# A change to a kernel

A Trainium2 kernel in raw Bass. Each change is traced through the code before it is run; then its result is given, and at the end why.

## The inputs

The reference program's inputs, by name, type and shape:

~~~text
L0_attn_x: float32 [16, 512, 128]
L0_attn_Wq: float32 [128, 512]
L0_attn_Wk: float32 [128, 512]
L0_attn_Wv: float32 [128, 512]
L0_attn_Wo: float32 [512, 128]
L0_ffn_w1_w: float32 [512, 128]
L0_ffn_w1_s: float32 [512]
L0_ffn_w2_w: float32 [512, 128]
L0_ffn_w2_s: float32 [512]
L0_ffn_h1_w: float32 [512, 512]
L0_ffn_h1_s: float32 [512]
L0_ffn_h2_w: float32 [512, 512]
L0_ffn_h2_s: float32 [512]
L0_ffn_w3_w: float32 [128, 512]
L0_ffn_w3_s: float32 [128]
~~~

## The kernel

This version passes the check below.

~~~python
from contextlib import ExitStack
import numpy as np
import concourse.bass as bass
from concourse import mybir
B, T, D = 16, 512, 128
H, DK = 16, 32
HID = 512
DECAY = 0.99
EPS = 1e-5
P = 128
NG = H // 4
NC = T // P
ITEMS = NG * NC
NU = NG * (NC - 1)
NM = HID // P
F32 = mybir.dt.float32
F32R = mybir.dt.float32r
ALU = mybir.AluOpType
ACT = mybir.ActivationFunctionType
NEWTON = 1
ROOT_STEPS = 2 + 5 * NEWTON
LOAD, LN1, XT, PROJ = -16, -15, -10, -8
LOAD_RES, WO, LN2A, LN2B, XT2, W12, H1, H2, W3, LN3 = 8, 19, 20, 21, 22, 23, 25, 29, 33, 34
FIRST_LOOPED, END_LOOPED = 3, B - 1
FIRST, END = -1, B + 2
def fills(slot):
    out = []
    for kind, off in (("w3", W3), ("wo", WO), ("xt2", XT2), ("xt", XT)):
        if off % ITEMS == slot:
            out.append((kind, 0, off))
    for kind, off in (("h1", H1), ("h2", H2)):
        for m in range(NM):
            if (off + m) % ITEMS == slot:
                out.append((kind, m, off + m))
    for m in range(NM):
        if (W12 + m // 2) % ITEMS == slot:
            out += [("gate", m, W12 + m // 2), ("up", m, W12 + m // 2)]
    for g in range(NG):
        off = PROJ + 4 * g
        for n, use in enumerate([("left", 2 * g), ("left", 2 * g + 1), ("kv", 2 * g), ("kv", 2 * g + 1)]):
            if (off + n // 2) % ITEMS == slot:
                out.append((*use, off + n // 2))
    return out
def mid_fills(slot):
    return fills(slot)[:(len(fills(slot)) + 1) // 2]
def end_fills(slot):
    return fills(slot)[(len(fills(slot)) + 1) // 2:]
RING = [(s, *use) for s in range(ITEMS) for use in fills(s)]
assert len(RING) % 2 == 0
def constants():
    k = DECAY ** -np.arange(T, dtype=np.float64)
    r, t = np.arange(P)[:, None], np.arange(P)[None, :]
    tri = (r <= t).astype(np.float64)
    p_mask = np.stack([tri / k[c * P:(c + 1) * P][None, :] for c in range(NC)], 1)
    d_mask = tri * (DECAY ** (t - r).astype(np.float64) - 1.0)
    quad = np.arange(P) // DK
    right_scale = np.where((quad % 2 == 1)[:, None], k[None, :], 1.0)
    tok_kappa = k.reshape(NC, P).T
    eps_t = EPS * k.reshape(NC, P).T ** 4
    sk = np.zeros((P, 2, 2, DK))
    e = np.zeros((P, 2, DK))
    for row in range(P):
        h, part = quad[row] // 2, quad[row] % 2
        sk[row, h] = 1.0 if part == 0 else 0.0
        if part:
            sk[row, h, 0] = -1.0
        e[row, h] = 1.0
    out = {"c_tri": tri, "c_pmask": p_mask.reshape(P, NC * P), "c_dmask": d_mask,
           "c_rscale": right_scale, "c_kappa": tok_kappa, "c_eps": eps_t,
           "c_kappa1": np.stack([tok_kappa, np.ones((P, NC))], 2).reshape(P, -1),
           "c_small": np.tile(np.repeat([-0.5, 1.5, EPS, 1.0], NC), (P, 1)),
           "c_sk": sk.reshape(P, -1), "c_e": e.reshape(P, -1), "c_id": np.eye(P)}
    return {n: np.ascontiguousarray(a.astype(np.float32)) for n, a in out.items()}
def build(nc, x, w_left, w_kv, w_o, w_1, w_2, h_1, h_2, w_3, f_1, f_2, f_h1, f_h2, f_3, tables, out):
    with ExitStack() as ctx:
        def sb(name, shape, dt=F32):
            return ctx.enter_context(nc.sbuf_tensor(name, shape, dt))
        def bank(name):
            return ctx.enter_context(nc.psum_tensor(name, [P, 512], F32))
        def sem(name):
            return ctx.enter_context(nc.semaphore(name))
        def halves(name, n):
            return sb(name + "_hi", [P, n], F32R), sb(name + "_lo", [P, n], F32R)
        wl, wkv = halves("wl", 8 * P), halves("wkv", 2 * 512)
        w1, w2 = halves("w1", HID), halves("w2", HID)
        wh1, wh2 = halves("wh1", NM * HID), halves("wh2", NM * HID)
        wo = sb("wo", [P, NG, D])
        w3 = sb("w3", [P, NM, D])
        sc1, sc2, sch1, sch2 = (sb(n, [P, NM]) for n in ("sc1", "sc2", "sch1", "sch2"))
        tri, dmask = sb("tri", [P, P]), sb("dmask", [P, P])
        pmask = sb("pmask", [P, NC, P])
        rscale = sb("rscale", [P, T])
        kappa, eps_t = sb("kappa", [P, NC]), sb("eps_t", [P, NC])
        kappa1 = sb("kappa1", [P, NC, 2])
        skmask = sb("skmask", [P, 2, 2 * DK])
        emask = sb("emask", [P, 2, DK])
        ident = sb("ident", [P, P])
        small, held = sb("small", [P, 4, NC]), sb("held", [P, 1])
        xin, x2 = sb("xin", [P, NC, D]), sb("x2", [P, NC, D])
        xn2 = sb("xn2", [P, NC, D])
        stats, mv = sb("stats", [P, 4, NC, 6]), sb("mv", [P, 4, NC, 2])
        rstd, newton = sb("rstd", [P, 4, NC]), sb("newton", [P, 4, NC])
        xt, xt2 = halves("xt", T), halves("xt2", T)
        left, right = sb("left", [P, NG, 2, T]), sb("right", [P, NG, 2, T])
        kn, vn = sb("kn", [P, NG, NC, P]), sb("vn", [P, NG, NC, P])
        kk = sb("kk", [P, 2, 4, 2, DK])
        pm, dm, wt = sb("pm", [P, 2, 4, P]), sb("dm", [P, 2, 4, P]), sb("wt", [P, 2, 4, P])
        skbd = sb("skbd", [P, 2, 2, 2 * DK])
        ebd = sb("ebd", [P, 2, 2, DK])
        qpn = sb("qpn", [P, 2, 2, P])
        ot = sb("ot", [P, NG, T])
        silu = sb("silu", [P, HID])
        pre = sb("pre", [P, 2, T])
        hid, gel = halves("hid", NM * T), halves("gel", NM * T)
        gel2 = sb("gel2", [P, NM, T])
        outt = gel2[:, 0, :].rearrange("p (c d) -> p c d", c=NC)
        ps_aw = ctx.enter_context(nc.psum_tensor("ps_aw", [P, 2, 512], F32))
        ps_x, ps_o = bank("ps_x"), bank("ps_o")
        ps_sk, ps_e = bank("ps_sk"), bank("ps_e")
        ps_f = [bank("ps_f0"), bank("ps_f1")]
        aw_v = ps_aw[:].rearrange("p k (w r t) -> p w r k t", w=2, r=2)
        a_v, w_v = aw_v[:, 0], aw_v[:, 1]
        x_v = ps_x[:, 0:2 * P].rearrange("p (r t) -> p r t", r=2)
        t_v = ps_o[:, P:3 * P].rearrange("p (r t) -> p r t", r=2)
        sk_v = ps_sk[:, 0:4 * DK].rearrange("p (r f) -> p r f", r=2)
        e_v = ps_e[:, 0:2 * DK].rearrange("p (r f) -> p r f", r=2)
        f_v = [b[:].rearrange("p (c d) -> p c d", c=4) for b in ps_f]
        s_const, s_hi, s_split, s_w3s = sem("const_loaded"), sem("weights_hi"), sem("weights_split"), sem("w3_scaled")
        s_x, s_xr, s_out = sem("x_loaded"), sem("xres_loaded"), sem("out_stored")
        s_ln = [sem(f"ln{i}_step") for i in range(4)]
        s_xt, s_xhi, s_xlo = sem("xt_ready"), sem("xt_hi"), sem("xt_lo")
        s_xt2, s_x2hi, s_x2lo = sem("xt2_ready"), sem("xt2_hi"), sem("xt2_lo")
        s_left, s_kv = sem("left_ready"), sem("kv_ready")
        s_leftc, s_rightc, s_kn, s_vn = sem("left_copied"), sem("right_copied"), sem("k_copied"), sem("v_copied")
        s_kk = sem("kappa_k")
        s_a, s_m = sem("scores_ready"), sem("scores_masked")
        s_xr_, s_p, s_d = sem("pd_ready"), sem("p_copied"), sem("d_copied")
        s_sk, s_skbd = sem("sk_ready"), sem("sk_spread")
        s_t, s_qpn = sem("qp_turned"), sem("qp_copied")
        s_w, s_wt = sem("weights_ready"), sem("weights_masked")
        s_o, s_ot = sem("o_ready"), sem("o_copied")
        s_e, s_ebd = sem("e_ready"), sem("e_spread")
        s_y, s_x2 = sem("y_ready"), sem("x2_added")
        s_gate, s_up, s_silu, s_h = sem("gate_ready"), sem("up_ready"), sem("silu_done"), sem("h_done")
        s_hhi, s_hlo = sem("pre_hi"), sem("pre_lo")
        s_h1, s_g1, s_h2, s_g2 = sem("h1_ready"), sem("gelu1_done"), sem("h2_ready"), sem("gelu2_done")
        s_w3, s_fin = sem("w3_ready"), sem("out_added")
        s_q = sem("q_copied")
        s_yc, s_w3c = sem("y_copied"), sem("w3_copied")
        s_root = [sem(f"ln{i}_root_step") for i in range(4)]
        def count(bb, per, index):
            return bb * per + (index + 1)
        def due(n):
            return not isinstance(n, int) or n > 0
        def has(it, off):
            return not isinstance(it, int) or 0 <= it - off // ITEMS < B
        def batch(it, off):
            return it - off // ITEMS
        def items(it, slot, lag):
            j = slot - lag
            bb = it if j >= 0 else it - 1
            if isinstance(bb, int) and not 0 <= bb < B:
                return None
            j %= ITEMS
            return bb, j, j // NC, j % NC
        def runs(eng, body):
            for it in range(FIRST, FIRST_LOOPED):
                body(it)
            with eng.Fori(FIRST_LOOPED, END_LOOPED) as it:
                body(it)
            for it in range(END_LOOPED, END):
                body(it)
        def freed_by(kind, n):
            return {
                "xt": [(s_xhi, 1, 0), (s_xlo, 1, 0)],
                "xt2": [(s_x2hi, 1, 0), (s_x2lo, 1, 0)],
                "left": [(s_leftc, 8, n)],
                "kv": [(s_kn, 8, n), (s_vn, 8, n)],
                "wo": [(s_yc, 1, 0)], "w3": [(s_w3c, 1, 0)],
                "gate": [(s_silu, 4, n)], "up": [(s_h, 4, n)],
                "h1": [(s_g1, 4, n)], "h2": [(s_g2, 4, n)],
            }[kind]
        def ring_place(kind, n):
            return next(i for i, u in enumerate(RING) if u[1:3] == (kind, n))
        def fill_bank(kind, n):
            return ring_place(kind, n) % 2
        def wait_bank_free(pe, it, kind, n):
            i = ring_place(kind, n)
            for back in range(2, 3 * len(RING), 2):
                turn, at = divmod(i - back, len(RING))
                _, pkind, pn, poff = RING[at]
                pit = it + turn
                if isinstance(pit, int) and not 0 <= pit - poff // ITEMS < B:
                    if pit < FIRST:
                        return
                    continue
                for s, per, index in freed_by(pkind, pn):
                    pe.wait_ge(s, count(batch(pit, poff), per, index))
                return
        NCONST = 11 + 4 + 3
        block = ctx.enter_context(nc.Block())
        def flat(tile):
            return tile.rearrange("p a b -> p (a b)")
        ffn_stage = [gel2[:, i, :] for i in range(NM)] + [ot[:, i, :] for i in range(NG)] + [pre[:, i, :] for i in range(2)]
        parts = [(w_1, w1), (w_2, w2)] + [(src[:, k * HID:(k + 1) * HID], [x_[:, k * HID:(k + 1) * HID] for x_ in pair])
                                          for src, pair in ((h_1, wh1), (h_2, wh2)) for k in range(NM)]
        raw = [(w_left, flat(left[:, 2]), wl), (w_kv, flat(left[:, 3]), wkv)] + [
            (src, stage, pair) for (src, pair), stage in zip(parts, ffn_stage)]
        raw3 = right[:, 3, 0, :].rearrange("p (m d) -> p m d", m=NM)
        row3 = right[:, 3, 1, 0:D]
        NRAW = len(raw)
        s_raw = [sem(f"raw_weights{n}_loaded") for n in range(NRAW)]
        @block.sync
        def _(sp):
            consts = [(tri[:], "c_tri"), (dmask[:], "c_dmask"), (pmask[:].rearrange("p c t -> p (c t)"), "c_pmask"),
                      (rscale[:], "c_rscale"), (kappa[:], "c_kappa"), (eps_t[:], "c_eps"),
                      (skmask[:].rearrange("p a b -> p (a b)"), "c_sk"), (emask[:].rearrange("p a b -> p (a b)"), "c_e"),
                      (ident[:], "c_id"), (small[:].rearrange("p a b -> p (a b)"), "c_small"),
                      (kappa1[:].rearrange("p a b -> p (a b)"), "c_kappa1")]
            def load(it):
                if has(it, LOAD):
                    bb = batch(it, LOAD)
                    if due(seen := count(bb, 1, -1)):
                        sp.wait_ge(s_xt, seen)
                    sp.dma_start(xin[:], x[bb].rearrange("(c p) d -> p c d", p=P)).then_inc(s_x, 16)
            def body(it):
                for slot in range(ITEMS):
                    if slot == LOAD % ITEMS and it is not FIRST:
                        load(it)
                    if slot == LOAD_RES % ITEMS and has(it, LOAD_RES):
                        bb = batch(it, LOAD_RES)
                        if due(seen := count(bb, 1, -1)):
                            sp.wait_ge(s_xt2, seen)
                        sp.dma_start(xn2[:], x[bb].rearrange("(c p) d -> p c d", p=P)).then_inc(s_xr, 16)
                    if slot == LN3 % ITEMS and has(it, LN3):
                        bb = batch(it, LN3)
                        sp.wait_ge(s_fin, count(bb, 1, 0))
                        sp.dma_start(out[bb].rearrange("(c p) d -> p c d", p=P), outt).then_inc(s_out, 16)
            load(FIRST)
            for n, (src, stage, _) in enumerate(raw[:2]):
                sp.dma_start(stage, src).then_inc(s_raw[n], 16)
            for n, (dst, name) in enumerate(consts):
                sp.dma_start(dst, tables[name]).then_inc(s_const, 16)
            for dst, src in ((sc1, f_1), (sc2, f_2), (sch1, f_h1), (sch2, f_h2)):
                sp.dma_start(dst[:], src).then_inc(s_const, 16)
            sp.dma_start(wo[:], w_o.rearrange("(g p) d -> p g d", p=P)).then_inc(s_const, 16)
            sp.dma_start(raw3, w_3.rearrange("(m p) d -> p m d", p=P)).then_inc(s_const, 16)
            sp.dma_start(row3, f_3).then_inc(s_const, 16)
            for n, (src, stage, _) in enumerate(raw[2:], 2):
                sp.dma_start(stage, src).then_inc(s_raw[n], 16)
            runs(sp, body)
            sp.wait_ge(s_out, 16 * B)
        @block.tensor
        def _(pe):
            mm = nc.tensor.matmul
            def three(dst, lo_hi_l, lo_hi_r, start=True, stop=True):
                (lh, ll), (rh, rl) = lo_hi_l, lo_hi_r
                mm(dst, ll, rh, start=start, stop=False)
                mm(dst, lh, rl, start=False, stop=False)
                return mm(dst, lh, rh, start=False, stop=stop)
            def scores(bb, j, g, c):
                n = count(bb, ITEMS, j)
                if c == 0:
                    pe.wait_ge(s_leftc, count(bb, 8, 2 * g + 1))
                    pe.wait_ge(s_rightc, count(bb, 8, 2 * g + 1))
                if due(seen := n - 1):
                    pe.wait_ge(s_m, seen)
                if due(seen := n - 3):
                    pe.wait_ge(s_wt, seen)
                for h in range(4):
                    r, q = h // 2, 64 * (h % 2) + DK
                    m = mm(a_v[:, r, h % 2, :], left[q:q + DK, g, r, c * P:(c + 1) * P],
                           right[q:q + DK, g, r, c * P:(c + 1) * P], start=True, stop=True)
                m.then_inc(s_a, 1)
            def pd(bb, j, g, c):
                n, b2 = count(bb, ITEMS, j), j % 2
                if c == 0:
                    pe.wait_ge(s_kn, count(bb, 8, 2 * g + 1))
                else:
                    if due(seen := count(bb, NU, 3 * g + c - 1)):
                        pe.wait_ge(s_skbd, seen)
                pe.wait_ge(s_m, n)
                if due(seen := n - 1):
                    pe.wait_ge(s_p, seen)
                if due(seen := n - 1):
                    pe.wait_ge(s_d, seen)
                for r in range(2):
                    if c:
                        mm(x_v[:, r, :], skbd[:, r].rearrange("p a b -> p (a b)"), right[:, g, r, c * P:(c + 1) * P],
                           start=True, stop=False, skip_group_check=True)
                    for part, src in ((0, dm), (1, pm)):
                        for hh in range(2):
                            q, h = 64 * hh + DK * part, 2 * r + hh
                            m = mm(x_v[q:q + DK, r, :], kn[:, g, c, h * DK:(h + 1) * DK], src[:, b2, h, :],
                                   start=(c == 0), stop=True, skip_group_check=True)
                m.then_inc(s_xr_, 1)
            def update_sk(bb, j, g, c):
                u = 3 * g + c
                pe.wait_ge(s_kk, count(bb, NU, u))
                if due(seen := count(bb, NU, u - 1)):
                    pe.wait_ge(s_skbd, seen)
                for r in range(2):
                    for hh in range(2):
                        h, q = 2 * r + hh, 64 * hh
                        kh = kn[:, g, c, h * DK:(h + 1) * DK]
                        mm(sk_v[q:q + DK, r, :], kh, kk[:, u % 2, h].rearrange("p a b -> p (a b)"),
                           start=(c == 0 and r == 0), stop=True, skip_group_check=True)
                        m = mm(sk_v[q + DK:q + 2 * DK, r, 0:DK], kh, kh, start=(c == 0 and r == 0), stop=True,
                               skip_group_check=True)
                m.then_inc(s_sk, 1)
            def turn_qp(bb, j, g, c):
                u = 3 * g + c
                pe.wait_ge(s_p, count(bb, ITEMS, j))
                if due(seen := count(bb, NU, u - 1)):
                    pe.wait_ge(s_qpn, seen)
                if due(seen := count(bb, ITEMS, j) - 2):
                    pe.wait_ge(s_ot, seen)
                for r in range(2):
                    m = nc.tensor.transpose(t_v[:, r, :], left[:, g, r, c * P:(c + 1) * P], ident[:])
                m.then_inc(s_t, 1)
            def weights(bb, j, g, c, newest):
                n = count(bb, ITEMS, j)
                if newest:
                    pe.wait_ge(s_m, count(newest[0], ITEMS, newest[1]))
                pe.wait_ge(s_p, n)
                pe.wait_ge(s_d, n)
                if due(seen := n - 1):
                    pe.wait_ge(s_wt, seen)
                for h in range(4):
                    r, q = h // 2, 64 * (h % 2)
                    m = mm(w_v[:, r, h % 2, :], left[q:q + 64, g, r, c * P:(c + 1) * P],
                           right[q:q + 64, g, r, c * P:(c + 1) * P], start=True, stop=True)
                m.then_inc(s_w, 1)
            def outputs(bb, j, g, c):
                n, b2 = count(bb, ITEMS, j), j % 2
                if c == 0:
                    pe.wait_ge(s_vn, count(bb, 8, 2 * g + 1))
                else:
                    if due(seen := count(bb, NU, 3 * g + c - 1)):
                        pe.wait_ge(s_ebd, seen)
                pe.wait_ge(s_wt, n)
                if due(seen := n - 1):
                    pe.wait_ge(s_ot, seen)
                if c:
                    for r in range(2):
                        mm(ps_o[64 * r:64 * r + 64, 0:P], ebd[:, r].rearrange("p a b -> p (a b)"),
                           right[:, g, r, c * P:(c + 1) * P], start=True, stop=False, skip_group_check=True)
                for h in range(4):
                    m = mm(ps_o[DK * h:DK * h + DK, 0:P], vn[:, g, c, h * DK:(h + 1) * DK], wt[:, b2, h, :],
                           start=(c == 0), stop=True, skip_group_check=True)
                m.then_inc(s_o, 1)
            def update_e(bb, j, g, c):
                u = 3 * g + c
                pe.wait_ge(s_qpn, count(bb, NU, u))
                if due(seen := count(bb, NU, u - 1)):
                    pe.wait_ge(s_ebd, seen)
                for r in range(2):
                    for hh in range(2):
                        h = 2 * r + hh
                        m = mm(e_v[64 * hh:64 * hh + 64, r, :], qpn[:, u % 2, r, 64 * hh:64 * hh + 64],
                               vn[:, g, c, h * DK:(h + 1) * DK], start=(c == 0 and r == 0), stop=True,
                               skip_group_check=True)
                m.then_inc(s_e, 1)
            def cols(pair, a, b):
                return pair[0][:, a:b], pair[1][:, a:b]
            def fill(it, kind, n, off):
                bb = batch(it, off)
                wait_bank_free(pe, it, kind, n)
                f = fill_bank(kind, n)
                dst = ps_f[f]
                if kind in ("xt", "xt2"):
                    src, s, t = (xin, s_ln[0], s_xt) if kind == "xt" else (xn2, s_ln[2], s_xt2)
                    pe.wait_ge(s, count(bb, 3, 2))
                    for c in range(NC):
                        m = nc.tensor.transpose(f_v[f][:, c, :], src[:, c, :], ident[:])
                    m.then_inc(t, 1)
                elif kind == "left":
                    pe.wait_ge(s_xlo, count(bb, 1, 0))
                    three(dst[:], cols(wl, n * P, (n + 1) * P), (xt[0][:], xt[1][:])).then_inc(s_left, 1)
                elif kind == "kv":
                    pe.wait_ge(s_xlo, count(bb, 1, 0))
                    g = n // 2
                    for i in range(2):
                        c = 2 * (n % 2) + i
                        m = three(dst[:, 256 * i:256 * i + 256], cols(xt, c * P, (c + 1) * P), cols(wkv, 256 * g, 256 * g + 256))
                    m.then_inc(s_kv, 1)
                elif kind == "wo":
                    if due(seen := count(bb, ITEMS, ITEMS - 1)):
                        pe.wait_ge(s_ot, seen)
                    for c in range(NC):
                        for g in range(NG):
                            m = mm(f_v[f][:, c, :], ot[:, g, c * P:(c + 1) * P], wo[:, g, :], start=(g == 0), stop=(g == NG - 1))
                    m.then_inc(s_y, 1)
                elif kind in ("gate", "up"):
                    pe.wait_ge(s_x2lo, count(bb, 1, 0))
                    w, s = (w1, s_gate) if kind == "gate" else (w2, s_up)
                    if isinstance(bb, int) and bb == 0 and n == 0:
                        pe.wait_ge(s_split, NRAW)
                        pe.wait_ge(s_w3s, 1)
                    three(dst[:], cols(w, n * P, (n + 1) * P), (xt2[0][:], xt2[1][:])).then_inc(s, 1)
                elif kind in ("h1", "h2"):
                    w, src, s = (wh1, hid, s_h1) if kind == "h1" else (wh2, gel, s_h2)
                    for k in range(NM):
                        if n == 0:
                            pe.wait_ge(s_hlo, count(bb, 8, k + (4 if kind == "h2" else 0)))
                        m = three(dst[:], cols(w, k * HID + n * P, k * HID + (n + 1) * P), cols(src, k * T, (k + 1) * T),
                                  start=(k == 0), stop=(k == NM - 1))
                    m.then_inc(s, 1)
                elif kind == "w3":
                    pe.wait_ge(s_g2, count(bb, 4, 3))
                    for c in range(NC):
                        for k in range(NM):
                            m = mm(f_v[f][:, c, :], gel2[:, k, c * P:(c + 1) * P], w3[:, k, :], start=(k == 0), stop=(k == NM - 1))
                    m.then_inc(s_w3, 1)
            def body(it):
                for slot in range(ITEMS):
                    i0, i1, i2, i3 = (items(it, slot, lag) for lag in range(4))
                    if i0:
                        scores(*i0)
                    if i1:
                        pd(*i1)
                        if i1[3] < NC - 1:
                            update_sk(*i1)
                    if i2 and i2[3] < NC - 1:
                        turn_qp(*i2)
                    for kind, n, off in mid_fills(slot):
                        if has(it, off):
                            fill(it, kind, n, off)
                    if i2:
                        weights(*i2, i0)
                    if i3:
                        if i2 and i2[3] < NC - 1:
                            pe.wait_ge(s_qpn, count(i2[0], NU, 3 * i2[2] + i2[3]))
                        outputs(*i3)
                        if i3[3] < NC - 1:
                            update_e(*i3)
                    for kind, n, off in end_fills(slot):
                        if has(it, off):
                            fill(it, kind, n, off)
            pe.wait_ge(s_const, 16 * NCONST)
            pe.wait_ge(s_split, 2)
            runs(pe, body)
        @block.scalar
        def _(act):
            fn = nc.scalar.activation
            def body(it):
                for slot in range(ITEMS):
                    i1, i2, i3 = (items(it, slot, lag) for lag in (1, 2, 3))
                    if i1:
                        bb, j, g, c = i1
                        act.wait_ge(s_xr_, count(bb, ITEMS, j))
                        for hh in range(2):
                            q = 64 * hh + DK
                            m = fn(left[q:q + DK, g, :, c * P:(c + 1) * P], x_v[q:q + DK, :, :], ACT.Copy)
                        m.then_inc(s_p, 1)
                        for hh in range(2):
                            q = 64 * hh
                            m = fn(right[q:q + DK, g, :, c * P:(c + 1) * P], x_v[q:q + DK, :, :], ACT.Copy)
                        m.then_inc(s_d, 1)
                    if i2 and i2[3] < NC - 1:
                        bb, j, g, c = i2
                        u = 3 * g + c
                        act.wait_ge(s_t, count(bb, NU, u))
                        if due(seen := count(bb, NU, u - 2)):
                            act.wait_ge(s_e, seen)
                        fn(qpn[:, u % 2], t_v[:, :, :], ACT.Copy).then_inc(s_qpn, 1)
                    for kind, n, off in mid_fills(slot):
                        if has(it, off):
                            fill(it, kind, n, off)
                    if i3:
                        bb, j, g, c = i3
                        act.wait_ge(s_o, count(bb, ITEMS, j))
                        if c == 0:
                            if due(seen := count(bb, 1, -1)):
                                act.wait_ge(s_y, seen)
                        fn(ot[:, g, c * P:(c + 1) * P], ps_o[:, 0:P], ACT.Copy).then_inc(s_ot, 1)
                    for kind, n, off in end_fills(slot):
                        if has(it, off):
                            fill(it, kind, n, off)
                    if isinstance(it, int) and it == FIRST and 6 <= slot < 6 + NRAW - 2:
                        high_half(slot - 4)
            def fill(it, kind, n, off):
                bb = batch(it, off)
                f = fill_bank(kind, n)
                src = ps_f[f][:]
                if kind == "xt":
                    act.wait_ge(s_xt, count(bb, 1, 0))
                    if due(seen := count(bb, 8, -1)):
                        act.wait_ge(s_kv, seen)
                    if due(seen := count(bb, 1, -1)):
                        act.wait_ge(s_xlo, seen)
                    fn(xt[0][:], src, ACT.Copy).then_inc(s_xhi, 1)
                elif kind == "xt2":
                    act.wait_ge(s_xt2, count(bb, 1, 0))
                    if due(seen := count(bb, 4, -1)):
                        act.wait_ge(s_up, seen)
                    if due(seen := count(bb, 1, -1)):
                        act.wait_ge(s_x2lo, seen)
                    fn(xt2[0][:], src, ACT.Copy).then_inc(s_x2hi, 1)
                elif kind == "left":
                    g = n // 2
                    act.wait_ge(s_left, count(bb, 8, n))
                    if due(seen := count(bb, ITEMS, 4 * g + 3 - ITEMS)):
                        act.wait_ge(s_w, seen)
                    fn(left[:, g, n % 2, :], src, ACT.Copy)
                    if due(seen := count(bb, ITEMS, 4 * g + 3 - ITEMS)):
                        act.wait_ge(s_o, seen)
                    fn(right[:, g, n % 2, :], src, ACT.Copy).then_inc(s_q, 1)
                    act.wait_ge(s_q, count(bb, 8, n))
                    for hh in range(2):
                        q = 64 * hh
                        m = fn(right[q + DK:q + 2 * DK, g, n % 2, :], ps_f[f][q:q + DK, :], ACT.Copy)
                    m.then_inc(s_leftc, 1)
                elif kind == "wo":
                    act.wait_ge(s_y, count(bb, 1, 0))
                    if due(seen := count(bb, 1, -1)):
                        act.wait_ge(s_fin, seen)
                    fn(x2[:].rearrange("p c d -> p (c d)"), src, ACT.Copy).then_inc(s_yc, 1)
                elif kind == "w3":
                    act.wait_ge(s_w3, count(bb, 1, 0))
                    fn(gel2[:, 0, :], src, ACT.Copy).then_inc(s_w3c, 1)
                elif kind == "kv":
                    g = n // 2
                    act.wait_ge(s_kv, count(bb, 8, n))
                    if due(seen := count(bb, ITEMS, 4 * g + 3 - ITEMS)):
                        act.wait_ge(s_xr_, seen)
                    v = src.rearrange("p (i k d) -> p i k d", i=2, k=2)
                    c = 2 * (n % 2)
                    fn(kn[:, g, c:c + 2, :], v[:, :, 0, :], ACT.Copy).then_inc(s_kn, 1)
                elif kind == "gate":
                    act.wait_ge(s_gate, count(bb, 4, n))
                    if due(seen := count(bb, 4, n - 1)):
                        act.wait_ge(s_h, seen)
                    fn(silu[:], src, ACT.Silu, scale=sc1[:, n:n + 1]).then_inc(s_silu, 1)
                elif kind == "h1":
                    act.wait_ge(s_h1, count(bb, 4, n))
                    if due(seen := count(bb, 8, 4 + n - 2)):
                        act.wait_ge(s_hlo, seen)
                    fn(pre[:, n % 2, :], src, ACT.Gelu, scale=sch1[:, n:n + 1]).then_inc(s_g1, 1)
                elif kind == "h2":
                    act.wait_ge(s_h2, count(bb, 4, n))
                    if due(seen := 16 * count(bb, 1, -1)):
                        act.wait_ge(s_out, seen)
                    fn(gel2[:, n, :], src, ACT.Gelu, scale=sch2[:, n:n + 1]).then_inc(s_g2, 1)
            def high_half(n):
                _, stage, (hi, _) = raw[n]
                act.wait_ge(s_raw[n], 16)
                fn(hi[:], stage, ACT.Copy).then_inc(s_hi, 1)
            for n in range(2):
                high_half(n)
            act.wait_ge(s_const, 16 * NCONST)
            runs(act, body)
        @block.vector
        def _(dve):
            tt, ts = nc.vector.tensor_tensor, nc.vector.tensor_scalar
            def per_head(m):
                return m.unsqueeze(1).unsqueeze(1).to_broadcast([P, 2, 2, P])
            def pairs(tile):
                return tile.rearrange("p (r k) t -> p r k t", r=2)
            LNS = (("ln1", LN1, s_x, 16, xin, xin), ("ln2a", LN2A, s_yc, 1, x2, x2), ("ln2b", LN2B, s_x2, 1, x2, xn2),
                   ("ln3", LN3, s_w3c, 1, outt, outt))
            def moments(which, bb):
                s, (_, _, made, step, src, _) = s_ln[which], LNS[which]
                dve.wait_ge(made, step * count(bb, 1, 0))
                for c in range(NC):
                    m = nc.vector.bn_stats(stats[:, which, c, :], src[:, c, :])
                m.then_inc(s, 1)
                dve.wait_ge(s, count(bb, 3, 0))
                nc.vector.tensor_copy(held[:], small[:, 0, 0:1])
                for c in range(NC):
                    m = nc.vector.bn_aggr(mv[:, which, c, :], stats[:, which, c, :])
                m.then_inc(s, 1)
            def normalise(which, bb):
                s, (_, _, _, _, src, dst) = s_ln[which], LNS[which]
                dve.wait_ge(s_root[which], count(bb, ROOT_STEPS, ROOT_STEPS - 1))
                for c in range(NC):
                    m = ts(dst[:, c, :], src[:, c, :], mv[:, which, c, 0:1], rstd[:, which, c:c + 1], ALU.subtract, ALU.mult)
                m.then_inc(s, 1)
            def body(it):
                for slot in range(ITEMS):
                    i0, i1, i2, i3 = (items(it, slot, lag) for lag in range(4))
                    if i0:
                        bb, j, g, c = i0
                        n = count(bb, ITEMS, j)
                        dve.wait_ge(s_a, n)
                        if due(seen := n - 2):
                            dve.wait_ge(s_xr_, seen)
                        tt(pairs(pm[:, j % 2]), a_v, per_head(pmask[:, c, :]), ALU.mult)
                        tt(pairs(dm[:, j % 2]), a_v, per_head(dmask[:]), ALU.mult).then_inc(s_m, 1)
                    if i1:
                        bb, j, g, c = i1
                        if c < NC - 1:
                            dve.wait_ge(s_sk, count(bb, NU, 3 * g + c))
                            for r in range(2):
                                m = tt(skbd[:, r], sk_v[:, r, :].unsqueeze(1).to_broadcast([P, 2, 2 * DK]), skmask[:], ALU.mult)
                            m.then_inc(s_skbd, 1)
                    for which, (_, off, *_) in enumerate(LNS):
                        if slot == off % ITEMS and has(it, off):
                            moments(which, batch(it, off))
                    for kind, n, off in mid_fills(slot):
                        if has(it, off):
                            fill(it, kind, n, off)
                    if i2:
                        bb, j, g, c = i2
                        n = count(bb, ITEMS, j)
                        dve.wait_ge(s_w, n)
                        if due(seen := n - 2):
                            dve.wait_ge(s_o, seen)
                        tt(pairs(wt[:, j % 2]), w_v, per_head(tri[:]), ALU.mult).then_inc(s_wt, 1)
                    if i3 and i3[3] < NC - 1:
                        bb, j, g, c = i3
                        dve.wait_ge(s_e, count(bb, NU, 3 * g + c))
                        for r in range(2):
                            m = tt(ebd[:, r], e_v[:, r, :].unsqueeze(1).to_broadcast([P, 2, DK]), emask[:], ALU.mult)
                        m.then_inc(s_ebd, 1)
                    for kind, n, off in end_fills(slot):
                        if has(it, off):
                            fill(it, kind, n, off)
                    for which, (_, off, *_) in enumerate(LNS):
                        if slot == off % ITEMS and has(it, off):
                            normalise(which, batch(it, off))
                    if isinstance(it, int) and it == FIRST and 6 <= slot < 6 + NRAW - 2:
                        low_half(slot - 4)
            def fill(it, kind, n, off):
                bb = batch(it, off)
                f = fill_bank(kind, n)
                src = ps_f[f][:]
                if kind in ("xt", "xt2"):
                    hi, lo = xt if kind == "xt" else xt2
                    dve.wait_ge(s_xhi if kind == "xt" else s_x2hi, count(bb, 1, 0))
                    tt(lo[:], src, hi[:].bitcast(F32), ALU.subtract).then_inc(s_xlo if kind == "xt" else s_x2lo, 1)
                elif kind == "kv":
                    g = n // 2
                    dve.wait_ge(s_kn, count(bb, 8, n))
                    if due(seen := count(bb, ITEMS, 4 * g + 3 - ITEMS)):
                        dve.wait_ge(s_o, seen)
                    v = src.rearrange("p (i k d) -> p i k d", i=2, k=2)
                    c = 2 * (n % 2)
                    tt(vn[:, g, c:c + 2, :], v[:, :, 1, :], kappa[:, c:c + 2].unsqueeze(2).to_broadcast([P, 2, P]),
                       ALU.mult).then_inc(s_vn, 1)
                elif kind == "up":
                    dve.wait_ge(s_up, count(bb, 4, n))
                    dve.wait_ge(s_silu, count(bb, 4, n))
                    if due(seen := count(bb, 8, n - 2)):
                        dve.wait_ge(s_hlo, seen)
                    nc.vector.scalar_tensor_tensor(out=pre[:, n % 2, :], in0=src, scalar=sc2[:, n:n + 1], in1=silu[:],
                                                   op0=ALU.mult, op1=ALU.mult).then_inc(s_h, 1)
            def low_half(n):
                _, stage, (hi, lo) = raw[n]
                dve.wait_ge(s_hi, n + 1)
                tt(lo[:], stage, hi[:].bitcast(F32), ALU.subtract).then_inc(s_split, 1)
            nc.vector.memset(ps_sk[:], 0.0)
            for n in range(2):
                low_half(n)
            dve.wait_ge(s_const, 16 * NCONST)
            tt(w3[:], raw3, row3.unsqueeze(1).to_broadcast([P, NM, D]), ALU.mult).then_inc(s_w3s, 1)
            runs(dve, body)
        @block.gpsimd
        def _(pool):
            tt = nc.gpsimd.tensor_tensor
            def root(which, bb):
                s, step = s_root[which], iter(range(ROOT_STEPS))
                v, y, z = mv[:, which, :, 1], rstd[:, which, :], newton[:, which, :]
                pool.wait_ge(s_ln[which], count(bb, 3, 1))
                def then(ins):
                    i = next(step)
                    ins.then_inc(s, 1)
                    if i < ROOT_STEPS - 1:
                        pool.wait_ge(s, count(bb, ROOT_STEPS, i))
                minus_half, three_halves, eps = (small[:, i, :] for i in range(3))
                then(tt(v, v, eps_t[:] if which == 1 else eps, ALU.add))
                then(tt(y, v, minus_half, ALU.pow))
                for _ in range(NEWTON):
                    then(tt(z, y, y, ALU.mult))
                    then(tt(z, z, v, ALU.mult))
                    then(tt(z, z, minus_half, ALU.mult))
                    then(tt(z, z, three_halves, ALU.add))
                    then(tt(y, y, z, ALU.mult))
            def body(it):
                for slot in range(ITEMS):
                    i0 = items(it, slot, 0)
                    if i0 and i0[3] < NC - 1:
                        bb, j, g, c = i0
                        u = 3 * g + c
                        pool.wait_ge(s_kn, count(bb, 8, 2 * g + c // 2))
                        if due(seen := count(bb, NU, u - 2)):
                            pool.wait_ge(s_sk, seen)
                        tt(kk[:, u % 2], kn[:, g, c, :].rearrange("p (h d) -> p h d", h=4).unsqueeze(2).to_broadcast([P, 4, 2, DK]),
                           kappa1[:, c, :].unsqueeze(1).unsqueeze(3).to_broadcast([P, 4, 2, DK]), ALU.mult).then_inc(s_kk, 1)
                    for which, off in enumerate((LN1, LN2A, LN2B, LN3)):
                        if slot == off % ITEMS and has(it, off):
                            root(which, batch(it, off))
                    if slot == LN2A % ITEMS and has(it, LN2A):
                        bb = batch(it, LN2A)
                        pool.wait_ge(s_ln[1], count(bb, 3, 2))
                        pool.wait_ge(s_xr, 16 * count(bb, 1, 0))
                        tt(x2[:], x2[:], xn2[:], ALU.add).then_inc(s_x2, 1)
                    if slot == LN3 % ITEMS and has(it, LN3):
                        bb = batch(it, LN3)
                        pool.wait_ge(s_ln[3], count(bb, 3, 2))
                        tt(outt, outt, x2[:], ALU.add).then_inc(s_fin, 1)
                    for kind, n, off in fills(slot):
                        if kind == "left" and has(it, off):
                            bb = batch(it, off)
                            pool.wait_ge(s_leftc, count(bb, 8, n))
                            tt(right[:, n // 2, n % 2, :], right[:, n // 2, n % 2, :], rscale[:], ALU.mult).then_inc(s_rightc, 1)
                        if kind in ("up", "h1") and has(it, off):
                            bb = batch(it, off)
                            i = n + (4 if kind == "h1" else 0)
                            (hi, lo), made, used = (hid, s_h, s_h1) if kind == "up" else (gel, s_g1, s_h2)
                            hi, lo = (y[:, n * T:(n + 1) * T] for y in (hi, lo))
                            pool.wait_ge(made, count(bb, 4, n))
                            if due(seen := count(bb, 4, -1)):
                                pool.wait_ge(used, seen)
                            if due(seen := count(bb, 8, i - 8)):
                                pool.wait_ge(s_hlo, seen)
                            tt(hi, pre[:, n % 2, :], small[:, 3, 0:1].to_broadcast([P, T]), ALU.mult).then_inc(s_hhi, 1)
                            pool.wait_ge(s_hhi, count(bb, 8, i))
                            tt(lo, pre[:, n % 2, :], hi.bitcast(F32), ALU.subtract).then_inc(s_hlo, 1)
            pool.wait_ge(s_const, 16 * NCONST)
            runs(pool, body)
def kernel(**inputs):
    import concourse.bacc as bacc
    from concourse.bass_utils import run_bass_kernel_spmd
    a = {n.removeprefix("L0_"): np.asarray(v) for n, v in inputs.items()}
    wq, wk, wv = (a[f"attn_W{n}"].reshape(D, H, DK) for n in "qkv")
    arrays = {
        "x": a["attn_x"],
        "w_left": np.stack([wq, wk], 2).reshape(D, 8 * P),
        "w_kv": np.stack([wk.reshape(D, NG, P), wv.reshape(D, NG, P)], 2).reshape(D, 2 * 512),
        "w_o": a["attn_Wo"],
        "w_1": a["ffn_w1_w"].T, "w_2": a["ffn_w2_w"].T,
        "h_1": a["ffn_h1_w"].T.reshape(NM, P, HID).transpose(1, 0, 2).reshape(P, NM * HID),
        "h_2": a["ffn_h2_w"].T.reshape(NM, P, HID).transpose(1, 0, 2).reshape(P, NM * HID),
        "w_3": a["ffn_w3_w"].T,
        "f_1": a["ffn_w1_s"].reshape(NM, P).T, "f_2": a["ffn_w2_s"].reshape(NM, P).T,
        "f_h1": a["ffn_h1_s"].reshape(NM, P).T, "f_h2": a["ffn_h2_s"].reshape(NM, P).T,
        "f_3": np.broadcast_to(a["ffn_w3_s"][None, :], (P, D)),
    }
    arrays = {n: np.ascontiguousarray(v) for n, v in arrays.items()}
    names = list(arrays)
    arrays |= constants()
    nc = bacc.Bacc("TRN2", target_bir_lowering=False, num_devices=1)
    aps = {n: nc.dram_tensor(n, v.shape, F32, kind="ExternalInput").ap() for n, v in arrays.items()}
    out = nc.dram_tensor("out", (B, T, D), F32, kind="ExternalOutput").ap()
    build(nc, *[aps[n] for n in names], {n: v for n, v in aps.items() if n.startswith("c_")}, out)
    r = run_bass_kernel_spmd(nc, [arrays], core_ids=[0])
    return r.results[0]["out"]
~~~

## The check

Each version is built for the chip and then run in the instruction-level simulator with its race detector on. The run must end, and the outputs must be finite and agree with the reference within bounds. A version can fail by a data race, a semaphore race, a deadlock, NaN or inf, wrong values, a read of memory that it has not written, or a refusal by the build. The simulator fills memory that was never written with NaN and refuses most reads of bytes that still belong to an earlier tile.

## Change 1, to the kernel above

~~~diff
--- before.py
+++ after.py
@@ -95,6 +95,7 @@
         skmask = sb("skmask", [P, 2, 2 * DK])
         emask = sb("emask", [P, 2, DK])
         ident = sb("ident", [P, P])
+        low_top, flag = sb("low_top", [P, 4]), sb("flag", [1, 1])
         small, held = sb("small", [P, 4, NC]), sb("held", [P, 1])
         xin, x2 = sb("xin", [P, NC, D]), sb("x2", [P, NC, D])
         xn2 = sb("xn2", [P, NC, D])
@@ -146,6 +147,7 @@
         s_h1, s_g1, s_h2, s_g2 = sem("h1_ready"), sem("gelu1_done"), sem("h2_ready"), sem("gelu2_done")
         s_w3, s_fin = sem("w3_ready"), sem("out_added")
         s_q = sem("q_copied")
+        s_low, s_flag = sem("low_halves_reduced"), sem("flag_ready")
         s_yc, s_w3c = sem("y_copied"), sem("w3_copied")
         s_root = [sem(f"ln{i}_root_step") for i in range(4)]
         def count(bb, per, index):
@@ -163,8 +165,8 @@
                 return None
             j %= ITEMS
             return bb, j, j // NC, j % NC
-        def runs(eng, body):
-            for it in range(FIRST, FIRST_LOOPED):
+        def runs(eng, body, first=FIRST):
+            for it in range(first, FIRST_LOOPED):
                 body(it)
             with eng.Fori(FIRST_LOOPED, END_LOOPED) as it:
                 body(it)
@@ -253,10 +255,11 @@
         @block.tensor
         def _(pe):
             mm = nc.tensor.matmul
-            def three(dst, lo_hi_l, lo_hi_r, start=True, stop=True):
+            def three(dst, lo_hi_l, lo_hi_r, start=True, stop=True, low_zero=False):
                 (lh, ll), (rh, rl) = lo_hi_l, lo_hi_r
-                mm(dst, ll, rh, start=start, stop=False)
-                mm(dst, lh, rl, start=False, stop=False)
+                if not low_zero:
+                    mm(dst, ll, rh, start=start, stop=False)
+                mm(dst, lh, rl, start=start and low_zero, stop=False)
                 return mm(dst, lh, rh, start=False, stop=stop)
             def scores(bb, j, g, c):
                 n = count(bb, ITEMS, j)
@@ -363,7 +366,7 @@
                 m.then_inc(s_e, 1)
             def cols(pair, a, b):
                 return pair[0][:, a:b], pair[1][:, a:b]
-            def fill(it, kind, n, off):
+            def fill(it, kind, n, off, low_zero):
                 bb = batch(it, off)
                 wait_bank_free(pe, it, kind, n)
                 f = fill_bank(kind, n)
@@ -397,14 +400,14 @@
                     if isinstance(bb, int) and bb == 0 and n == 0:
                         pe.wait_ge(s_split, NRAW)
                         pe.wait_ge(s_w3s, 1)
-                    three(dst[:], cols(w, n * P, (n + 1) * P), (xt2[0][:], xt2[1][:])).then_inc(s, 1)
+                    three(dst[:], cols(w, n * P, (n + 1) * P), (xt2[0][:], xt2[1][:]), low_zero=low_zero).then_inc(s, 1)
                 elif kind in ("h1", "h2"):
                     w, src, s = (wh1, hid, s_h1) if kind == "h1" else (wh2, gel, s_h2)
                     for k in range(NM):
                         if n == 0:
                             pe.wait_ge(s_hlo, count(bb, 8, k + (4 if kind == "h2" else 0)))
                         m = three(dst[:], cols(w, k * HID + n * P, k * HID + (n + 1) * P), cols(src, k * T, (k + 1) * T),
-                                  start=(k == 0), stop=(k == NM - 1))
+                                  start=(k == 0), stop=(k == NM - 1), low_zero=low_zero)
                     m.then_inc(s, 1)
                 elif kind == "w3":
                     pe.wait_ge(s_g2, count(bb, 4, 3))
@@ -412,7 +415,7 @@
                         for k in range(NM):
                             m = mm(f_v[f][:, c, :], gel2[:, k, c * P:(c + 1) * P], w3[:, k, :], start=(k == 0), stop=(k == NM - 1))
                     m.then_inc(s_w3, 1)
-            def body(it):
+            def body(it, low_zero=False):
                 for slot in range(ITEMS):
                     i0, i1, i2, i3 = (items(it, slot, lag) for lag in range(4))
                     if i0:
@@ -425,7 +428,7 @@
                         turn_qp(*i2)
                     for kind, n, off in mid_fills(slot):
                         if has(it, off):
-                            fill(it, kind, n, off)
+                            fill(it, kind, n, off, low_zero)
                     if i2:
                         weights(*i2, i0)
                     if i3:
@@ -436,10 +439,17 @@
                             update_e(*i3)
                     for kind, n, off in end_fills(slot):
                         if has(it, off):
-                            fill(it, kind, n, off)
+                            fill(it, kind, n, off, low_zero)
             pe.wait_ge(s_const, 16 * NCONST)
             pe.wait_ge(s_split, 2)
-            runs(pe, body)
+            body(FIRST)
+            body(FIRST + 1)
+            pe.wait_ge(s_flag, 1)
+            low_max = pe.value_load(flag[0:1, 0:1].bitcast(mybir.dt.int32))
+            with pe.If(low_max == 0):
+                runs(pe, lambda it: body(it, True), FIRST + 2)
+            with pe.Else():
+                runs(pe, body, FIRST + 2)
         @block.scalar
         def _(act):
             fn = nc.scalar.activation
@@ -621,6 +631,11 @@
                             normalise(which, batch(it, off))
                     if isinstance(it, int) and it == FIRST and 6 <= slot < 6 + NRAW - 2:
                         low_half(slot - 4)
+                    if isinstance(it, int) and it == FIRST + 1 and slot == 0:
+                        for i, (_, lo) in enumerate((w1, w2, wh1, wh2)):
+                            m = nc.vector.tensor_reduce(low_top[:, i:i + 1], lo[:].bitcast(F32), mybir.AxisListType.X,
+                                                        ALU.max, apply_absolute_value=True)
+                        m.then_inc(s_low, 1)
             def fill(it, kind, n, off):
                 bb = batch(it, off)
                 f = fill_bank(kind, n)
@@ -678,6 +693,9 @@
                     then(tt(y, y, z, ALU.mult))
             def body(it):
                 for slot in range(ITEMS):
+                    if isinstance(it, int) and it == FIRST + 1 and slot == 4:
+                        pool.wait_ge(s_low, 1)
+                        nc.gpsimd.tensor_reduce(flag[:], low_top[:], mybir.AxisListType.XYZWC, ALU.max).then_inc(s_flag, 1)
                     i0 = items(it, slot, 0)
                     if i0 and i0[3] < NC - 1:
                         bb, j, g, c = i0
~~~

### Trace

1. The diff, hunk by hunk.
- `low_top` [128, 4] and `flag` [1, 1] are added in SBUF.
- Semaphores `s_low` and `s_flag` are added.
- `runs` gains `first`.
- `three` gains `low_zero`, which drops the `ll, rh` matmul and moves `start` to the next one.
- PE `fill` and `body` pass `low_zero` to gate, up, h1 and h2 (banks `ps_f0`, `ps_f1`).
- PE runs `body(-1)` and `body(0)`, waits on `s_flag`, loads `flag`, and branches with `If`/`Else`.
- DVE at iteration 0, slot 0, reduces the four `lo` tensors into `low_top`.
- Pool at iteration 0, slot 4, reduces `low_top` into `flag`.

2. Space. The new tensors take 16 and 4 bytes per partition. The large tensors sum to about 201 KiB: weights 56, `wo`/`w3` 4, masks about 7, x tiles 6, `xt`/`xt2` 8, `left`/`right` 32, `kn`/`vn` 16, item tiles about 18, `ot` 8, `silu`/`pre` 6, `hid`/`gel` 32, `gel2` 8. Usable space is about 208 KiB, so the growth fits.

3. Does any fill that depends on the flag run before PE knows it? `ITEMS` is 16. Gate 0 has offset 23, and 23 // 16 = 1, so batch 0 comes at iteration 1. h1 starts at 25, iteration 1 too; h2 reaches offset 32, iteration 2. At iterations -1 and 0 `has(it, off)` is false for all four kinds. Iteration 1 is `FIRST + 2`, where the branch starts, so the split point is right.

4. Accumulation with `low_zero`. With k = 0 the first matmul issued is `mm(dst, lh, rl, start=start and low_zero, ...)`, start true. For k = 1..3 start is false. With `low_zero` false the second call gets `start=False`, as before. One start per group holds in both forms, and the dropped product is exactly zero when every low half is zero.

5. Is the flag's test sound? `apply_absolute_value=True` and `ALU.max` yield a value at or above 0, and +0.0 has bits 0. `bitcast(int32) == 0` is then true only for all-zero low halves. The reduction covers `w1`, `w2`, `wh1`, `wh2`, exactly the tensors that `low_zero` affects; `wl` and `wkv` keep three products.

6. Cycle over the new waits? PE needs `s_flag` after `body(0)`. Pool gives it at slot 4 of iteration 0, after `s_low`, which DVE gives at slot 0 of iteration 0. DVE's slot 0 needs `s_a` = 1, issued by PE in `body(0)`. Pool's slots 0 to 3 need products of PE, ACT and DVE from work that PE has issued by the end of `body(0)`. Nothing there needs iteration 1 of PE, so no cycle shows.

7. Pool and PE hand-over. `low_top` is written by four DVE reductions with the increment on the last; Pool waits `s_low` at 1 before reading. `flag` is written once and PE waits `s_flag` at 1. Pool reads and writes SBUF only. Reduction across partitions is what the Trainium skill's GPSIMD page assigns to that engine. The exact builder rules of `value_load`, `If` and `Else` are not printed.

8. Who writes the bytes that the DVE reduction reads? `low_half(n)`, also on DVE: `tt(lo[:], stage, hi[:].bitcast(F32), ALU.subtract).then_inc(s_split, 1)`. `NRAW` is 2 + 2 + 8 = 12. In iteration -1, slots 6 to 15 run `low_half(2)` to `low_half(11)`. `raw[2]` and `raw[3]` are `w1` and `w2`, 4 to 7 are `wh1`, 8 to 11 are `wh2`. All four tensors are written in program order before the read, so no NaN from unwritten bytes if order holds.

9. Is that order enforced by a wait? The reduction has no wait of its own; no DVE line waits on `s_split`. The DVE stream from `low_half(11)` at slot 15 onward: slot 0 of iteration 0 has item j = 0, so `dve.wait_ge(s_a, 1)`, the `pm` product, the `dm` product; i1, i2 and i3 are None (batch -1); no LN falls at slot 0 (they fall at 1, 4, 5, 2); the fills that run at slot 0 are `left` 4 and 5, which DVE ignores. Then come the four reductions.

10. Could `s_a` = 1 carry the order indirectly? `scores` for j = 0 waits `s_leftc` 2 and `s_rightc` 2, from left 0 and 1 at slot 8 of iteration -1. PE itself waited only `s_split` 2. PE's last fills before it are kv 2 and 3 at slot 13; what they can inherit from DVE is `s_xlo` (slot 6) and `s_vn` of kv 0 and 1 (slot 9), hence at most `low_half(4)` from slot 8. `low_half(9)`, `(10)` and `(11)` run at slots 13 to 15, after all of that. Nothing DVE waits on follows from their completion.

11. Does DVE program order suffice? The Trainium skill's VectorE page says the DRAIN does not make a same-engine read-after-write safe, and a semaphore is needed as a rule; it also reports that one intervening DVE op removed the stale read when measured. Here intervening ops exist (`pm`, `dm`, and three reductions before `wh2`), so stale bytes on silicon are doubtful. For a detector that orders accesses by completions and waits, though, the pair is unordered.

12. Do the printed lines treat a same-engine hazard as needing a wait? `moments` waits `s` between `bn_stats` and `bn_aggr`; ACT waits `s_q` before rewriting part of `right`; Pool waits `s_hhi` before reading `hi`, and every `root` step waits on the one before. The new read is the one place where an engine reads its own output without such a wait. PE's own read of those halves does wait, with `pe.wait_ge(s_split, NRAW)`.

13. The values would probably be right, since the simulator's DVE works in order, and either branch computes the product. The fault concerns ordering only.

14. Weighing. The flag chain, split point, accumulation and bit test close. The open place is `tensor_reduce(... lo[:].bitcast(F32) ...)` against `low_half(9..11)`, a read after write on VectorE with no semaphore between, present on every schedule. The forecast is a data race on a `wh2` low half. The remaining doubt is whether the detector takes queue order on DVE as enough, and the unseen builder rules for the branch.

Verdict before the run: it fails with a data race (chance of passing: 33 in 100).

### Result

The version failed with a data race.

~~~text
RaceCondition: Single-core race (core 0)
READ(wh1_lo) without proper synchronization with prior op WRITE(wh1_lo) which is DVE instruction #24, but this READ is only synchronized with DVE instructions through #23.
Prior Instruction I-12543 : DVE TensorTensor wait:S[weights_hi]>=6 out=[dt.float32r@wh1_lo_set+512:[[2048, 128], [1, 512]]] in=[dt.float32@gel2_set+1536:[[2048, 128], [1, 512]], dt.float32@wh1_hi_set+512:[[2048, 128], [1, 512]]] op=AluOpType.subtract  update:S[weights_split]++1
Current Instruction I-12565 : DVE TensorReduce out=[dt.float32@low_top_set+2:[[4, 128], [1, 1]]] in=[dt.float32@wh1_lo_set:[[2048, 128], [1, 2048]]] op=AluOpType.max axis=AxisListType.X apply_absolute_value=True 
~~~

## Trying a fix

Steps 9 and 10: the third reduction (`low_top_set+2`, over `wh1_lo`) reads what `low_half(5)` wrote (`S[weights_hi]>=6`, offset 512), the first half beyond step 10's bound, before step 14's `wh2`. A DVE wait on all `NRAW` increments of `s_split` must precede the four reductions.

~~~diff
--- before.py
+++ after.py
@@ -633,4 +633,5 @@
                         low_half(slot - 4)
                     if isinstance(it, int) and it == FIRST + 1 and slot == 0:
+                        dve.wait_ge(s_split, NRAW)
                         for i, (_, lo) in enumerate((w1, w2, wh1, wh2)):
                             m = nc.vector.tensor_reduce(low_top[:, i:i + 1], lo[:].bitcast(F32), mybir.AxisListType.X,
~~~

`low_half` runs twice before `runs` and ten times in iteration -1, so `s_split` reaches exactly 12 from instructions already ahead in the DVE stream; the wait ends and covers `wh1` and `wh2` alike. `s_low` and `s_flag` order the later reads. The remaining risk is a fault that the race hid: the Pool reduction to `flag`, the PE register load, or how the detector treats the two branches with their loops. Chance of passing: 85 in 100.

The patched version passed the check.

The pass confirms that one wait on `s_split`, for 12 increments from the same queue, leaves none of the four reductions in a race (only those of `wh1` and `wh2` read halves beyond the bound); it was not run on a chip. This cures the fault and keeps the whole change. The `w1` reduction now also waits for `low_half(11)`, which it does not need. The run does not show which branch PE took, so the other one is not proven.

## Why change 1 failed

The rule comes from the message: queue order on DVE does not count as completion. Before the change PE was the only engine to read these halves, after `pe.wait_ge(s_split, NRAW)`.

The bound follows from the DVE count: with `low_half(4)` at 21, the `vn` products of kv 0 and 1 are the last two that PE's `s_vn` waits pass back through `s_a`.

On a chip, stale data is unlikely. The VectorE page asks for a semaphore, but measured that one intervening DVE op removes the stale read, and several stand here even after `low_half(11)` (not run).

The trace in hindsight. Steps 9 to 12 decided it.

Step 14 is false in "a data race on a `wh2` low half" and too narrow in "against `low_half(9..11)`": by step 10's own bound `low_half(5)` to `low_half(11)` were all uncovered, and the `wh1` reduction comes before the `wh2` one.

The result settles step 14's doubt whether DVE queue order is enough for the detector: it is not. The patched version's pass shows, for this check, that the build accepts `value_load`, `If` and `Else`, which step 7 left unseen, and that the branch taken runs; it does not show which one that was.

To carry over. When a change adds a read on an engine of data that the same engine wrote earlier, look for a semaphore wait that covers the last such write; bound what other waits carry back, and name the first write beyond that bound.
